# A change to a kernel

A Trainium2 kernel in Tile for eight cores. Each change is traced through the code before it is run; then its result is given, and at the end why.

## The inputs

From the reference program:

~~~python
kernel_name = 'mk_decoder_postln_d1_seqx_r8_688a04'
~~~

The reference program's inputs, by name, type and shape, before any split over the cores:

~~~text
x: bfloat16 [64, 64, 256]
ctx_2048: bfloat16 [64, 64, 256]
L0_attn_qn_g: bfloat16 [256]
L0_attn_qn_b: bfloat16 [256]
L0_attn_kvn_g: bfloat16 [256]
L0_attn_kvn_b: bfloat16 [256]
L0_attn_Wq: bfloat16 [256, 256]
L0_attn_bq: bfloat16 [256]
L0_attn_Wkv: bfloat16 [256, 512]
L0_attn_bkv: bfloat16 [512]
L0_attn_Wo: bfloat16 [256, 256]
L0_attn_bo: bfloat16 [256]
L0_attn_ln_g: bfloat16 [16]
L0_attn_ln_b: bfloat16 [16]
L0_xattn_w_in: bfloat16 [192, 64]
L0_xattn_b_in: bfloat16 [192]
L0_xattn_w_out: bfloat16 [64, 64]
L0_xattn_b_out: bfloat16 [64]
L0_xattn_w_ct: bfloat16 [64, 64]
L0_xattn_b_ct: bfloat16 [64]
L0_ffn_w_gate_up: bfloat16 [2048, 256]
L0_ffn_w_proj: bfloat16 [256, 1024]
~~~

## The kernel

This version passes the check below. Parts that the changes do not touch are left out, as marked.

~~~python
from contextlib import ExitStack
import ml_dtypes
import numpy as np
import concourse.bass as bass
import concourse.tile as tile
from concourse import mybir
ACT = mybir.ActivationFunctionType
ALU = mybir.AluOpType
AX = mybir.AxisListType
BF = mybir.dt.bfloat16
F32 = mybir.dt.float32
N_CORES = 8
def input_shard_spec():
    mesh = ("core_a", "core_b", "hbm")
    return {
        "x": (mesh, None, None),
        "ctx_2048": (mesh, None, None),
        "L0_ffn_w_gate_up": (mesh, None),
        "L0_ffn_w_proj": (None, mesh),
    }
def _consts():
    f = np.arange(128)
    pos = np.arange(64, dtype=np.float32)
    freqs = (np.arange(0, 16, 2, dtype=np.float32) / np.float32(16)) * np.float32(np.log(np.float32(30000.0)))
    ang = (pos[:, None] * freqs[None, :]).astype(np.float32)
    fr = (f % 16) // 2
    par = np.stack([((f % 32) // 16 == p).astype(np.float32) for p in range(2)], axis=1)
    quad = np.stack([((f % 32) // 8 == i).astype(np.float32) for i in range(4)], axis=1)
    f32 = np.concatenate([par, quad], axis=1).astype(np.float32)
    ident = np.eye(128)
    same = (f[:, None] // 16 == f[None, :] // 16).astype(np.float64)
    m = np.eye(128) - same / 16.0
    sw = np.zeros((128, 128))
# ... lines 34 to 48 left out
    q = np.arange(64)
    ge = (k[:, None] <= q[None, :]).astype(np.float64)
    le = (q[None, :] <= k[:, None]).astype(np.float64)
    lo = (f < 64)[:, None]
    on = np.ones((128, 64))
    band = np.stack([np.where(lo, on, ge), np.where(lo, le, on), np.where(lo, ge, le),
# ... lines 55 to 66 left out
    kk = np.arange(256)
    causq = np.where(f[:, None] % 64 >= np.arange(64)[None, :], 1.0, 0.0)
    bandq = np.stack([np.abs(f[:, None] + 128 * c - kk[None, :]) <= 64 for c in range(2)], axis=1).astype(np.float64)
    cg = np.concatenate([causq, bandq.reshape(128, 512)], axis=1)
    cg = np.concatenate([cg, (cg - 1.0) * 3e38], axis=1).astype(ml_dtypes.bfloat16)
    parts = [("ident", ident), ("cs", csb), ("mT", m.T), ("mswT", msw.T), ("varsel", varsel), ("rep", rep),
             ("sel", sel * (np.arange(128) < 32)[:, None, None]), ("causal", ge), ("osel", osel), ("band", band), ("oxat", oxat)]
    cols, off, mats = {}, 0, []
    for name, a in parts:
# ... lines 76 to 81 left out
    bf = np.concatenate(mats, axis=1).astype(ml_dtypes.bfloat16)
    return f32, bf, cg, cols
def kernel(tc, ins, outs):
    nc = tc.nc
# ... lines 86 to 99 left out
    ):
        def S():
            return psS.tile([128, 1024], F32, name="S", tag="S")
        def G():
            return psG.tile([128, 512], F32, name="G", tag="G")
        def O():
            return psO.tile([128, 512], F32, name="O", tag="O")
        def M(shape, dt=F32):
            return psM.tile(shape, dt, name="M", tag="M")
        onesf = cp.tile([128, 256], BF, name="ones")
        nc.vector.memset(onesf[:], 1.0)
        brow = cp.tile([128, 640], BF, name="brow")
        nc.vector.memset(brow[:].bitcast(F32), 0.0)
        r_bo = cp.tile([128, 256], BF, name="r_bo")
        nc.vector.memset(r_bo[:].bitcast(F32), 0.0)
        ones = onesf
        onec = cp.tile([128, 1], BF, name="onec")
        nc.vector.memset(onec[:], 1.0)
        epsc = cp.tile([128, 1], F32, name="epsc")
        nc.vector.memset(epsc[:], 1e-5)
        nhalf = cp.tile([128, 4], F32, name="nhalf")
        nc.vector.memset(nhalf[:], -0.5)
        dma = nc.sync.dma_start
        one = lambda ap: ap.rearrange("(o n) -> o n", o=1)
        xt = cp.tile([128, 4, 256], BF, name="xt")
        xv = ins["x"].rearrange("(t b) s d -> (b s) t d", b=2)
        dma(out=xt[:, 0:2, :], in_=xv[:, 0:2, :])
        cb = cp.tile([128, cb_np.shape[1]], BF, name="cb")
# ... lines 128 to 130 left out
        vec = cp.tile([14, 128], BF, name="vec")
# ... lines 132 to 137 left out
        wkv = cp.tile([128, 2, 512], BF, name="wkv")
        dma(out=wkv[:], in_=ins["L0_attn_Wkv"].rearrange("(c p) n -> p c n", c=2))
        wq = cp.tile([128, 2, 256], BF, name="wq")
        dma(out=wq[:], in_=ins["L0_attn_Wq"].rearrange("(c p) n -> p c n", c=2))
        dma(out=cb[:, c1:c2], in_=cb_d[:, c1:c2])
        gb16 = cp.tile([16, 2], BF, name="gb16")
        nc.gpsimd.dma_start(out=gb16[:, 0:1], in_=ins["L0_attn_ln_g"].rearrange("(n o) -> n o", o=1))
        nc.gpsimd.dma_start(out=gb16[:, 1:2], in_=ins["L0_attn_ln_b"].rearrange("(n o) -> n o", o=1))
        cf = cp.tile([128, cf_np.shape[1]], F32, name="cf")
# ... lines 147 to 149 left out
        bdn = cp.tile([64, 5, 64], BF, name="bdn")
# ... lines 151 to 157 left out
        wo = cp.tile([128, 2, 256], BF, name="wo")
        dma(out=wo[:], in_=ins["L0_attn_Wo"].rearrange("(c p) n -> p c n", c=2))
        wsh = cp.tile([128, 768], BF, name="wsh")
# ... lines 161 to 164 left out
        enc = cp.tile([128, 4, 256], BF, name="enc")
        dma(out=enc[:], in_=ins["ctx_2048"].rearrange("(t b) s d -> (b s) t d", b=2))
        C = lambda nm: cb[:, cols[nm][0]:cols[nm][1]]
# ... lines 168 to 179 left out
        r_bout = cp.tile([128, 128], BF, name="r_bout")
        nc.vector.memset(r_bout[:].bitcast(F32), 0.0)
        bx = cp.tile([128, 5, 2, 64], BF, name="bx")
        binq, bink, binv, bout, bctr = (bx[:, i].rearrange("p u f -> p (u f)") for i in range(5))
        def ln_stats(src_list, tag):
            n = len(src_list)
            st = sm.tile([128, n, 6], F32, name="st" + tag, tag="st" + tag)
            mv = sm.tile([128, n, 2], F32, name="mv" + tag, tag="mv" + tag)
            for i, s in enumerate(src_list):
                nc.vector.bn_stats(out=st[:, i, :], in_=s)
            for i, s in enumerate(src_list):
                nc.vector.bn_aggr(out=mv[:, i, :], in_=st[:, i, :])
            return mv
        def rstd_pool(var, n, eps, tag):
            ve = sm.tile([128, n], F32, name="ve" + tag, tag="ve" + tag)
            nc.gpsimd.tensor_scalar(out=ve[:], in0=var, scalar1=eps, scalar2=1.0, op0=ALU.add, op1=ALU.mult)
            rs = sm.tile([128, n], F32, name="rs" + tag, tag="rs" + tag)
            nc.gpsimd.tensor_tensor(out=rs[:], in0=ve[:], in1=nhalf[:, 0:n], op=ALU.pow)
            return rs
        def rstd_act(var, n, tag):
            ve = sm.tile([128, n], F32, name="ve" + tag, tag="ve" + tag)
            nc.scalar.activation(out=ve[:], in_=var, func=ACT.Ln, bias=epsc[:, 0:1])
            rs = sm.tile([128, n], F32, name="rs" + tag, tag="rs" + tag)
            nc.scalar.activation(out=rs[:], in_=ve[:], func=ACT.Exp, scale=-0.5)
            return rs
        def ln_apply(dst, src, tag, act=False):
            mv = ln_stats([src], tag)
            rs = rstd_act(mv[:, :, 1], 1, tag) if act else rstd_pool(mv[:, :, 1], 1, 1e-5, tag)
            return nc.vector.tensor_scalar(out=dst, in0=src, scalar1=mv[:, 0, 0:1], scalar2=rs[:, 0:1],
                                           op0=ALU.subtract, op1=ALU.mult)
        vself, vx = [], []
        for i in range(2):
            v = cp.tile([128, 2, 16, 32], BF, name=f"vself{i}")
            vself.append(v)
            v = cp.tile([128, 4, 16, 32], BF, name=f"vx{i}")
# ... lines 215 to 217 left out
        xn = cp.tile([128, 4, 256], BF, name="xn")
        x1 = cp.tile([128, 4, 256], BF, name="x1")
        x2 = cp.tile([128, 4, 256], BF, name="x2")
        vecT = cp.tile([128, 14], F32, name="vecT")
        vecb = cp.tile([128, 14], BF, name="vecb")
        gpar = cp.tile([128, 2, 2], F32, name="gpar")
        bdt = cp.tile([128, 5, 128], BF, name="bdt")
        nc.gpsimd.memset(bdt[:].bitcast(F32), 0.0)
        wqs = cp.tile([128, 2, 256], BF, name="wqs")
        wkvs = cp.tile([128, 2, 512], BF, name="wkvs")
        marks = {}
        wrm = psO.tile([128, 512], F32, name="O", tag="O")
        def warm(rhs, n):
            w = int(rhs.shape[-1])
            for _ in range(n):
                nc.tensor.matmul(wrm[:, 0:w], lhsT=onesf[:, 0:128], rhs=rhs, start=True, stop=True)
        def setup_vec():
            pv = M([128, 14], BF)
            nc.tensor.transpose(pv[:], vec[:], ident[0:14, 0:14])
            nc.vector.tensor_copy(out=vecT[:], in_=pv[:])
            nc.vector.tensor_copy(out=vecb[:], in_=pv[:])
            for c in range(2):
                nc.vector.tensor_scalar(out=wkvs[:, c, :], in0=wkv[:, c, :], scalar1=vecT[:, 4 + c:5 + c], scalar2=None,
                                        op0=ALU.mult)
            for c in range(2):
                nc.vector.tensor_scalar(out=wqs[:, c, :], in0=wq[:, c, :], scalar1=vecT[:, c:c + 1], scalar2=None,
                                        op0=ALU.mult)
        bcol = cp.tile([128, 6], BF, name="bcol")
        def setup_bias():
            pr = M([128, 6])
            nc.tensor.matmul(pr[:], lhsT=ident, rhs=vecb[:, 8:14], start=True, stop=False, skip_group_check=True)
            for j in (2, 3, 4, 5, 0, 1):
                w, v, fs = (wq, 2, 128 * j) if j < 2 else (wkv, 6, 128 * j - 256)
                for c in range(2):
                    nc.tensor.matmul(pr[:, j:j + 1], lhsT=w[:, c, fs:fs + 128], rhs=vecb[:, v + c:v + c + 1], start=False,
                                     stop=(j == 1 and c == 1), skip_group_check=True)
            nc.vector.tensor_copy(out=bcol[:], in_=pr[:])
        def setup_bo():
            pr = M([128, 256])
            for c in range(2):
                nc.tensor.matmul(pr[0:1, :], lhsT=bcol[:, 4 + c:5 + c], rhs=wo[:, c, :], start=(c == 0), stop=False)
            nc.tensor.matmul(pr[0:1, :], lhsT=onec[:], rhs=brow[:, 384:640], start=False, stop=True)
            nc.scalar.copy(out=r_bo[0:1, :], in_=pr[0:1, :])
        def setup_gb():
            pg = M([128, 2])
            nc.tensor.matmul(pg[:], lhsT=rep[0:16, :], rhs=gb16[:], start=True, stop=True)
            gbv = cp.tile([128, 2], F32, name="gbv")
            nc.vector.tensor_copy(out=gbv[:], in_=pg[:])
            g2b = cp.tile([128, 2], F32, name="g2b")
            nc.vector.tensor_scalar(out=g2b[:], in0=gbv[:], scalar1=gbv[:, 0:1], scalar2=None, op0=ALU.mult)
            for p in range(2):
                nc.vector.tensor_scalar(out=gpar[:, p, :], in0=g2b[:], scalar1=parm[:, p:p + 1], scalar2=None, op0=ALU.mult)
        state = {}
        chk = cp.tile([128, 8], F32, name="chk")
        cgt = cp.tile([128, 1152], BF, name="cgt")
        def check(c, z, rz):
            junk = wk.tile([128, 256], BF, name="junk")
            nc.vector.scalar_tensor_tensor(out=junk[:], in0=z, scalar=1.0, in1=rz, op0=ALU.mult, op1=ALU.mult,
                                           accum_out=chk[:, c:c + 1])
        wall = cp.tile([128, 8, 768], BF, name="wall")
        def weights():
            w3 = wsh[:].rearrange("p (g e) -> p g e", e=64)
            gs = cp.tile([128, 12], F32, name="gs")
            for e in range(3):
                nc.vector.tensor_reduce(out=gs[:, 4 * e:4 * e + 4], in_=w3[:, 4 * e:4 * e + 4], axis=AX.X, op=ALU.add,
                                        apply_absolute_value=True)
            gsb = cp.tile([128, 12], BF, name="gsb")
            nc.vector.tensor_scalar(out=gsb[:], in0=gs[:], scalar1=1.0 / 64.0, scalar2=None, op0=ALU.mult)
            nc.vector.tensor_scalar(out=gsb[:], in0=gsb[:], scalar1=1e-8, scalar2=None, op0=ALU.max)
            gt = cp.tile([128, 2, 12], F32, name="gt")
            nc.vector.tensor_scalar(out=gt[:, 0, :], in0=gsb[:], scalar1=257.0 / 512.0, scalar2=None, op0=ALU.mult)
            nc.vector.tensor_scalar(out=gt[:, 1, :], in0=gsb[:], scalar1=-257.0 / 512.0, scalar2=None, op0=ALU.mult)
            bc12 = lambda ap: ap.rearrange("p (g o) -> p g o", o=1).broadcast_to([128, 12, 64])
            qa = cp.tile([128, 12, 64], BF, name="qa")
            qb = cp.tile([128, 12, 64], BF, name="qb")
            state["w"] = (w3, gt, gsb, qa, qb)
        def weights_q(e):
            w3, gt, gsb, qa, qb = state["w"]
            if True:
                g_ = slice(4 * e, 4 * e + 4)
                bc4 = lambda ap: ap[:, g_].rearrange("p (g o) -> p g o", o=1).broadcast_to([128, 4, 64])
                nc.vector.tensor_tensor(out=qa[:, g_], in0=w3[:, g_], in1=bc4(gt[:, 0, :]), op=ALU.is_gt)
                nc.vector.tensor_tensor(out=qb[:, g_], in0=w3[:, g_], in1=bc4(gt[:, 1, :]), op=ALU.is_lt)
                nc.gpsimd.tensor_tensor(out=qa[:, g_], in0=qa[:, g_], in1=qb[:, g_], op=ALU.subtract)
                nc.gpsimd.tensor_tensor(out=qa[:, g_], in0=qa[:, g_], in1=bc4(gsb[:]), op=ALU.mult)
            state["qf"] = qa[:].rearrange("p g e -> p (g e)")
        def weights_send():
            qf = state["qf"]
            pw = M([128, 768], BF)
            for rt in range(2):
                for c in range(2):
                    nc.tensor.transpose(pw[:, c * 256 + rt * 128:c * 256 + rt * 128 + 128],
                                        qf[:, rt * 256 + c * 128:rt * 256 + c * 128 + 128], ident)
            for dt in range(2):
                nc.tensor.transpose(pw[:, 512 + dt * 128:640 + dt * 128], qf[:, 512 + dt * 128:640 + dt * 128], ident)
            wmine = cp.tile([128, 768], BF, name="wmine")
            nc.scalar.copy(out=wmine[:], in_=pw[:])
            with tc.collective(replica_groups=[list(range(8))], shared_outs=[wall[:]], sems=1) as cc:
                (recv,) = cc.sems
                cc.remote_dma_broadcast_einops(wall[:], wmine[:], remote_sem=recv, repeat="R p f -> S p R f")
                cc.wait_inc(recv, 16, acquire=[wall[:]])
        def setup_x():
            pb = M([128, 5, 64])
            for j in range(5):
                for u in range(2):
                    if j < 4:
                        nc.tensor.matmul(pb[64 * u:64 * u + 64, j, :], lhsT=bdn[:, j, :], rhs=ident[0:64, 0:64],
                                         start=True, stop=True)
                    else:
                        nc.tensor.matmul(pb[64 * u:64 * u + 64, j, :], lhsT=ident[0:64, 0:64], rhs=bdn[:, j, :],
                                         start=True, stop=True)
            for u in range(2):
                pr = slice(64 * u, 64 * u + 64)
                nc.scalar.copy(out=bdt[pr, :, pr], in_=pb[pr, :, :])
            for u in range(2):
                nc.gpsimd.tensor_copy(out=bx[:, :, u, :], in_=brow[:, 0:320].rearrange("p (j f) -> p j f", j=5))
        def setup_bout():
            pv_ = M([128, 1])
            nc.tensor.matmul(pv_[:], lhsT=binv, rhs=onec[:], start=True, stop=True)
            bvc = cp.tile([128, 1], BF, name="bvc")
            nc.vector.tensor_copy(out=bvc[:], in_=pv_[:])
            pb2 = M([128, 128])
            nc.tensor.matmul(pb2[0:1, :], lhsT=bvc[:], rhs=bdt[:, 3, :], start=True, stop=False)
            nc.tensor.matmul(pb2[0:1, :], lhsT=onec[:], rhs=bout, start=False, stop=True)
            nc.vector.tensor_copy(out=r_bout[0:1, :], in_=pb2[0:1, :])
        def softmax_rows(sc, n, w, mul, neg, scale):
            v = lambda tl: tl[:].rearrange("p (h k) -> p h k", k=w)
            b = lambda st: st[:].rearrange("p (h o) -> p h o", o=1).broadcast_to([128, n, w])
            s_ = wk.tile([128, 1024], F32, name="gs_", bufs=1)
            mx = sm.tile([128, n], F32, name=f"gm{n}")
            pb = wk.tile([128, 1024], BF, name="gp_", bufs=1)
            nc.vector.tensor_tensor(out=mul.tshape(s_), in0=mul.tshape(sc), in1=mul(), op=ALU.mult)
            nc.vector.tensor_tensor(out=mul.tshape(s_), in0=mul.tshape(s_), in1=neg(), op=ALU.add)
            nc.vector.tensor_reduce(out=mx[:], in_=v(s_), axis=AX.X, op=ALU.max)
            nc.vector.tensor_tensor(out=v(s_), in0=v(s_), in1=b(mx), op=ALU.subtract)
            nc.scalar.activation(out=s_[:], in_=s_[:], func=ACT.Exp, scale=scale)
            nc.vector.tensor_reduce(out=mx[:], in_=v(s_), axis=AX.X, op=ALU.add)
            nc.vector.reciprocal(out=mx[:], in_=mx[:])
            nc.vector.tensor_tensor(out=v(pb), in0=v(s_), in1=b(mx), op=ALU.mult)
            return pb
        class Mask:
            def __init__(self, ap, tshape):
                self.ap, self.tshape = ap, tshape
            def __call__(self):
                return self.ap
        def self_scores_safe(P, qk, qm):
            g64 = lambda tl: tl[:].rearrange("p (h k) -> p h k", k=64)
            cq = lambda o: cgt[:, o:o + 64].rearrange("p (o k) -> p o k", o=1).broadcast_to([128, 16, 64])
            sc = S()
            for rp in range(2):
                for r in range(2):
                    rr = slice(64 * rp + 32 * r, 64 * rp + 32 * r + 32)
                    for j in range(2):
                        for a in range(2):
                            c0 = 512 * r + 64 * (4 * rp + 2 * j + a)
                            for b in range(2):
                                ts = slice(64 * b, 64 * b + 64)
                                nc.tensor.matmul(sc[64 * b:64 * b + 64, c0:c0 + 64], lhsT=qm[rr, j, a, ts],
                                                 rhs=qk[rr, 2 + j, ts], start=True, stop=True)
            pb = softmax_rows(sc, 16, 64, Mask(cq(0), g64), Mask(cq(576), g64), 0.25)
            st = S()
            for h in range(16):
                for b in range(2):
                    bs = slice(64 * b, 64 * b + 64)
                    nc.tensor.matmul(st[bs, 64 * h:64 * h + 64], lhsT=pb[bs, 64 * h:64 * h + 64], rhs=ident[bs, bs],
                                     start=True, stop=True)
            for r in range(2):
                nc.vector.tensor_copy(out=P[:].rearrange("p (rp r) n -> p rp r n", r=2)[:, :, r, :],
                                      in_=st[:, 512 * r:512 * r + 512].rearrange("p (rp n) -> p rp n", rp=2))
        def x_score_safe(t, k):
            qks, qm, vs, Ps = state[t]
            i, n = k // 2, k % 2
            g4 = lambda tl: tl[:].rearrange("p (g n) -> p g n", g=2)
            bq = lambda o: cgt[:, o:o + 512].rearrange("p (o n) -> p o n", o=1).broadcast_to([128, 2, 512])
            sc = S()
            for qd in range(2):
                rr = slice(64 * n + 32 * qd, 64 * n + 32 * qd + 32)
                for c in range(2):
                    b = 512 * qd + 256 * c
                    nc.tensor.matmul(sc[:, b:b + 256], lhsT=qm[rr, i, 128 * c:128 * c + 128], rhs=qks[rr, 1, :],
                                     start=True, stop=True)
            pb = softmax_rows(sc, 4, 256, Mask(bq(64), g4), Mask(bq(640), g4), 8.0 ** -0.5)
            st = S()
            for qd in range(2):
                for hi, blocks in ((0, ((0, 0), (0, 1), (2, 1), (2, 2), (2, 3))), (1, ((1, 0), (1, 1), (1, 2), (3, 2), (3, 3)))):
                    for s, (kb, q) in enumerate(blocks):
                        nc.tensor.matmul(st[64 * hi:64 * hi + 64, 512 * qd + 64 * s:512 * qd + 64 * s + 64],
                                         lhsT=pb[:, 512 * qd + 256 * (q // 2) + 64 * kb:512 * qd + 256 * (q // 2) + 64 * kb + 64],
                                         rhs=ident[:, 64 * (q % 2):64 * (q % 2) + 64], start=True, stop=True)
            P = wk.tile([128, 2, 320], BF, name="Px", tag="Px", bufs=10)
            nc.vector.tensor_copy(out=P[:], in_=st[:].rearrange("p (g n) -> p g n", g=2)[:, :, 0:320])
            Ps[k] = P
        def self_gen(t, safe=False):
            def bank():
                if t > 0 or safe:
                    return G()[:]
                return S()[:, 0:512]
            mv = ln_stats([xt[:, t, :]], "0")
            rs = rstd_act(mv[:, :, 1], 1, "0") if t < 2 else rstd_pool(mv[:, :, 1], 1, 1e-5, "0")
            nc.vector.tensor_scalar(out=xn[:, t, :], in0=xt[:, t, :], scalar1=mv[:, 0, 0:1],
                                    scalar2=rs[:, 0:1], op0=ALU.subtract, op1=ALU.mult)
            yield
            pt = M([128, 2, 128], BF)
            for c in range(2):
                nc.tensor.transpose(pt[:, c, :], xn[:, t, c * 128:(c + 1) * 128], ident)
            xT = wk.tile([128, 2, 128], BF, name="xT")
            (nc.scalar.copy if t < 2 else nc.vector.tensor_copy)(out=xT[:], in_=pt[:])
            msq = sm.tile([128, 1], F32, name="msq")
            nc.vector.scalar_tensor_tensor(out=msq[:], in0=mv[:, :, 0], scalar=mv[:, 0, 0:1], in1=mv[:, :, 1], op0=ALU.mult,
                                           op1=ALU.add)
            nc.vector.tensor_scalar(out=msq[:], in0=msq[:], scalar1=1e-24, scalar2=6.4e6, op0=ALU.max, op1=ALU.mult)
            erc = sm.tile([128, 1], BF, name="erc")
            nc.vector.reciprocal(out=erc[:], in_=msq[:])
            yield
            p = bank()
            p4 = p.rearrange("p (j n) -> p j n", j=4)
            for j in (2, 3, 0, 1):
                w, fs = (wqs, 128 * j) if j < 2 else (wkvs, 128 * j - 256)
                for c in range(2):
                    nc.tensor.matmul(p4[:, j, :], lhsT=w[:, c, fs:fs + 128], rhs=xT[:, c, :], start=(j == 2 and c == 0),
                                     stop=False, skip_group_check=True)
            nc.tensor.matmul(p4, lhsT=ident, rhs=bcol[:, 0:4].rearrange("p (j o) -> p j o", o=1).broadcast_to([128, 4, 128]),
                             start=False, stop=True, skip_group_check=True)
            qb_ = wk.tile([128, 512], BF, name="qb_")
            nc.scalar.copy(out=qb_[:], in_=p)
            rc = wk.tile([128, 512], BF, name="rc")
            rsn = wk.tile([128, 512], BF, name="rsn")
            bct = lambda ap: ap.rearrange("p (o s) -> p o s", o=1).broadcast_to([128, 8, 64])
            v3 = lambda ap: ap.rearrange("p (o s) -> p o s", s=64)
            nc.vector.tensor_tensor(out=v3(rc[:]), in0=v3(qb_[:]), in1=bct(cosT), op=ALU.mult)
            eng = nc.vector
            eng.tensor_tensor(out=v3(rsn[:]), in0=v3(qb_[:]), in1=bct(sinT), op=ALU.mult)
            vs = vself[t % 2]
            pvv = M([128, 256])
            for c in range(2):
                nc.tensor.matmul(pvv[:], lhsT=xT[:, c, :], rhs=wkvs[:, c, 256:512], start=(c == 0), stop=(c == 1))
            for u in range(2):
                ps_ = slice(64 * u, 64 * u + 64)
                dst = vs[ps_, u].rearrange("p h c -> p (h c)").rearrange("p (n c) -> p n c", c=64)
                f = dst[:, :, 0:16]
                dst = bass.AP(f.tensor, f.offset, [list(f.ap[0]), [64, 8], [48, 2], [1, 16]])
                nc.scalar.copy(out=dst, in_=pvv[ps_].rearrange("p (n a d) -> p n a d", a=2, d=16))
            yield
            cps = bank()
            nc.tensor.matmul(cps, lhsT=mT, rhs=rc[:], start=True, stop=False)
            nc.tensor.matmul(cps, lhsT=mswT, rhs=rsn[:], start=False, stop=True)
            csb = wk.tile([128, 4, 128], BF, name="csb")
            csq = wk.tile([128, 4, 128], BF, name="csq")
            nc.scalar.copy(out=csb[:].rearrange("p j n -> p (j n)"), in_=cps)
            eng = nc.vector
            eng.tensor_tensor(out=csq[:], in0=csb[:], in1=csb[:], op=ALU.mult)
            yield
            pvar = M([128, 128])
            for j in range(4):
                nc.tensor.matmul(pvar[:], lhsT=varsel[:, j, :], rhs=csq[:, j, :], start=(j == 0), stop=False)
            nc.tensor.matmul(pvar[:], lhsT=erc[:].broadcast_to([128, 128]), rhs=ident, start=False, stop=True)
            lnv = sm.tile([128, 128], F32, name="lnv")
            nc.scalar.activation(out=lnv[:], in_=pvar[:], func=ACT.Ln)
            rst = sm.tile([128, 128], BF, name="rst")
            nc.scalar.activation(out=rst[:], in_=lnv[:], func=ACT.Exp, scale=-0.5)
            yield
            qk = wk.tile([128, 4, 128], BF, name="qk")
            qm = wk.tile([128, 2, 2, 128], BF, name="qm")
            p = bank()
            for j in range(4):
                nc.tensor.matmul(p[:, 128 * j:128 * j + 128], lhsT=sel[:, j, :], rhs=rst[:], start=True, stop=True)
            nc.vector.tensor_tensor(out=qk[:], in0=csb[:], in1=p.rearrange("p (j n) -> p j n", j=4), op=ALU.mult)
            for par in range(2):
                eng = nc.vector
                eng.tensor_scalar(out=qm[:, :, par, :], in0=qk[:, 0:2, :], scalar1=gpar[:, par, 0:1],
                                  scalar2=gpar[:, par, 1:2], op0=ALU.mult, op1=ALU.add)
            yield
            P = wk.tile([128, 4, 256], BF, name="P")
            if safe:
                self_scores_safe(P, qk, qm)
            for rp in range(0 if safe else 2):
                sc = S()
                for j in range(2):
                    for r in range(2):
                        rr = slice(64 * rp + 32 * r, 64 * rp + 32 * r + 32)
                        for b in range(2):
                            ts = slice(64 * b, 64 * b + 64)
                            nc.tensor.matmul(sc[64 * b:64 * b + 64, 512 * r + 128 * j:512 * r + 128 * j + 128],
                                             lhsT=qk[rr, 2 + j, ts], rhs=qm[rr, j, :, ts], start=True, stop=True)
                pp = P[:, 2 * rp:2 * rp + 2, :]
                nc.scalar.activation(out=pp, in_=sc[:].rearrange("p (r n) -> p r n", r=2)[:, :, 0:256], func=ACT.Exp, scale=0.25)
                p3 = pp.rearrange("p r (o q) -> p (r o) q", q=64)
                marks[t, "mask"] = nc.vector.tensor_tensor(out=p3, in0=p3,
                                        in1=causal.rearrange("p (o q) -> p o q", o=1).broadcast_to([128, 8, 64]),
                                        op=ALU.mult)
            yield
            P6 = P[:].rearrange("p r (j a q) -> p r j a q", j=2, a=2)
            zo = bank()
            o4 = zo[:, 0:256].rearrange("p (j b q) -> p j b q", j=2, b=2)
            z4 = zo[:, 256:512].rearrange("p (j b q) -> p j b q", j=2, b=2)
            for b in range(2):
                for a in range(2):
# ... lines 515 to 525 left out
            lnz = wk.tile([128, 256], F32, name="lnz")
            nc.scalar.activation(out=lnz[:], in_=zo[:, 256:512], func=ACT.Ln)
            rz = wk.tile([128, 256], F32, name="rz")
            nc.scalar.activation(out=rz[:], in_=lnz[:], func=ACT.Exp, scale=-1.0)
            aT = wk.tile([128, 2, 128], BF, name="aT")
# ... lines 531 to 541 left out
        def x_prep(t):
# ... lines 543 to 547 left out
            qks = wk.tile([128, 2, 256], BF, name="qks")
            nc.scalar.copy(out=qks[:], in_=pqk[:])
            qm = wk.tile([128, 4, 256], BF, name="xqm")
            for i in range(4):
                if i < 3 or t == 0:
                    nc.vector.tensor_scalar(out=qm[:, i, :], in0=qks[:, 0, :], scalar1=quadm[:, i:i + 1], scalar2=None,
                                            op0=ALU.mult)
                else:
# ... lines 556 to 563 left out
            def put(p0, p1, g0, s0, n):
                f = fl[p0:p1, g0:g0 + n]
                dst = bass.AP(f.tensor, f.offset, [list(f.ap[0]), [128, n], [40, 4], [1, 8]])
                nc.scalar.copy(out=dst, in_=src[p0:p1, s0:s0 + n])
            put(0, 128, 0, 0, 8)
            put(0, 64, 8, 4, 4)
            put(64, 128, 12, 0, 4)
            state[t] = (qks, qm, vs, [None] * 8)
        def x_score(t, k):
            qks, qm, vs, Ps = state[t]
            i, n = k // 2, k % 2
            sc = S()
            for qd in range(2):
                rr = slice(64 * n + 32 * qd, 64 * n + 32 * qd + 32)
                b = 512 * qd
                kb = lambda k_: qks[rr, 1, 64 * k_:64 * k_ + 64]
                nc.tensor.matmul(sc[0:64, b + 128:b + 320], lhsT=kb(2), rhs=qm[rr, i, 64:256], start=True, stop=True)
                nc.tensor.matmul(sc[64:128, b:b + 192], lhsT=kb(1), rhs=qm[rr, i, 0:192], start=True, stop=True)
                nc.tensor.matmul(sc[0:64, b:b + 128], lhsT=kb(0), rhs=qm[rr, i, 0:128], start=True, stop=True)
                nc.tensor.matmul(sc[64:128, b + 192:b + 320], lhsT=kb(3), rhs=qm[rr, i, 128:256], start=True, stop=True)
            P = wk.tile([128, 2, 320], BF, name="Px", tag="Px", bufs=10)
            nc.scalar.activation(out=P[:], in_=sc[:].rearrange("p (g n) -> p g n", g=2)[:, :, 0:320], func=ACT.Exp,
                                 scale=8.0 ** -0.5)
            pv4 = P[:].rearrange("p g (s q) -> p g s q", q=64)
            eng = nc.gpsimd if t > 0 and k % 2 == 1 and k < 7 else nc.vector
            state[t, "mask"] = eng.tensor_tensor(out=pv4, in0=pv4,
                                    in1=band.rearrange("p (o s) q -> p o s q", o=1).broadcast_to([128, 2, 5, 64]),
                                    op=ALU.mult)
            Ps[k] = P
        AVSEQ = [(0, 0, 128, 0, 0, 128), (1, 192, 320, 0, 128, 256), (2, 128, 192, 1, 64, 128), (3, 128, 192, 2, 128, 192)]
        def x_av(t, i):
# ... lines 595 to 598 left out
            for den in range(2):
                base = 256 * den
                for s, (va, a, b, vo, qa, qb) in enumerate(AVSEQ):
                    for n in range(2):
                        for qd in range(2):
                            g = 2 * n + qd
                            P = Ps[2 * i + n]
# ... lines 606 to 609 left out
        def x_post_a(t, safe=False):
            o = state[t, "o"]
            rz = wk.tile([128, 256], F32, name="rzx")
            lnz = wk.tile([128, 256], F32, name="lnzx")
            nc.scalar.activation(out=lnz[:], in_=o[:, 256:512], func=ACT.Ln)
            state[t, "rz"] = nc.scalar.activation(out=rz[:], in_=lnz[:], func=ACT.Exp, scale=-1.0)
            oT = wk.tile([128, 256], BF, name="oT")
            nc.vector.tensor_tensor(out=oT[:], in0=o[:, 0:256], in1=rz[:], op=ALU.mult)
            state[t, "oT"] = oT
            if not safe:
                check(4 + t, o[:, 256:512], rz[:])
        def x_post_b(t):
            pw_ = M([128, 256])
            nc.tensor.matmul(pw_[:], lhsT=r_bout[:], rhs=ones[:], start=True, stop=False)
            nc.tensor.matmul(pw_[:], lhsT=bdt[:, 3, :], rhs=state[t, "oT"][:], start=False, stop=True)
            y = wk.tile([128, 256], BF, name="y")
            nc.vector.scalar_tensor_tensor(out=y[:], in0=pw_[:], scalar=0.0, in1=enc[:, t, :], op0=ALU.max, op1=ALU.mult)
            state[t, "y"] = y
        def x_post_c(t):
            pc = M([128, 256])
            nc.tensor.matmul(pc[:], lhsT=ident, rhs=x1[:, t, :], start=True, stop=False)
            nc.tensor.matmul(pc[:], lhsT=bctr, rhs=ones[:], start=False, stop=False)
            nc.tensor.matmul(pc[:], lhsT=bdt[:, 4, :], rhs=state[t, "y"][:], start=False, stop=True)
            ln_apply(x2[:, t, :], pc[:], "2", act=(t < 3))
        ov = out.rearrange("b s d -> (b s) d").rearrange("(r t p) d -> t p r d", r=8, t=4)
        EPS = float(np.finfo(np.float32).eps)
        UNITS = {"a": (0, 1), "b": (2,), "c": (3,)}
        fin, every = {}, {}
        for key, tiles in UNITS.items():
            w = 256 * len(tiles) + (2 if key == "c" else 0)
            fin[key] = cp.tile([128, w], BF, name="fin" + key)
            every[key] = cp.tile([128, 8, w], BF, name="every" + key)
        def ffn_in(key):
            tiles = UNITS[key]
            n = len(tiles)
            pt2 = M([128, 2, 128 * n], BF)
            for u, t in enumerate(tiles):
                for c in range(2):
                    nc.tensor.transpose(pt2[:, c, 128 * u:128 * u + 128], x2[:, t, 128 * c:128 * c + 128], ident)
            x2T = wk.tile([128, 2, 128 * n], BF, name=f"x2T{n}")
            nc.vector.tensor_copy(out=x2T[:], in_=pt2[:])
            hh = wk.tile([128, 8, 128 * n], BF, name=f"hh{n}")
            hs = wk.tile([128, 8, 128 * n], BF, name=f"hs{n}")
            state[key] = (tiles, x2T, hh, hs)
        def gu_mm(dst, x2T, n, base, hts):
            w = 128 * n
            for k, ht in enumerate(hts):
                for c in range(2):
                    off = c * 256 + (ht % 2) * 128
                    nc.tensor.matmul(dst[:, w * k:w * k + w], lhsT=wall[:, base + ht // 2, off:off + 128],
                                     rhs=x2T[:, c, :], start=(c == 0), stop=(c == 1))
        def ffn_early(key, g):
            tiles, x2T, hh, hs = state[key]
            if g == 0:
                state[key, "gate"] = wk.tile([128, 4, 512], BF, name="gate", bufs=1)
                state[key, "up"] = wk.tile([128, 4, 512], BF, name="up", bufs=1)
            pg_ = G()
            gu_mm(pg_[:], x2T, 2, 0, (2 * g, 2 * g + 1))
            nc.scalar.copy(out=state[key, "gate"][:, g, :], in_=pg_[:])
            pu_ = M([128, 512])
            gu_mm(pu_[:], x2T, 2, 4, (2 * g, 2 * g + 1))
            nc.vector.tensor_copy(out=state[key, "up"][:, g, :], in_=pu_[:])
        def ffn_early_act(key):
            tiles, x2T, hh, hs = state[key]
            for g in range(4):
                sg = wk.tile([128, 512], BF, name="sg", bufs=4)
                nc.scalar.activation(out=sg[:], in_=state[key, "gate"][:, g, :], func=ACT.Silu)
                hv = hh[:, 2 * g:2 * g + 2, :].rearrange("p k n -> p (k n)")
                nc.vector.tensor_tensor(out=hv, in0=sg[:], in1=state[key, "up"][:, g, :], op=ALU.mult)
        def ffn_early_sq(key):
            tiles, x2T, hh, hs = state[key]
            for g in range(4):
                hv = hh[:, 2 * g:2 * g + 2, :].rearrange("p k n -> p (k n)")
                hq = hs[:, 2 * g:2 * g + 2, :].rearrange("p k n -> p (k n)")
                if g == 0:
                    nc.gpsimd.tensor_tensor(out=hq, in0=hv, in1=hv, op=ALU.mult)
                else:
                    nc.scalar.activation(out=hq, in_=hv, func=ACT.Square)
        def ffn_tile(key, g):
            tiles, x2T, hh, hs = state[key]
            pgu = S()
            hts = range(4 * g, 4 * g + 4)
            gu_mm(pgu[:, 0:512], x2T, 1, 0, hts)
            gu_mm(pgu[:, 512:1024], x2T, 1, 4, hts)
            sg = wk.tile([128, 512], BF, name="sg", bufs=4)
            nc.scalar.activation(out=sg[:], in_=pgu[:, 0:512], func=ACT.Silu)
            hv = hh[:, 4 * g:4 * g + 4, :].rearrange("p k n -> p (k n)")
            hq = hs[:, 4 * g:4 * g + 4, :].rearrange("p k n -> p (k n)")
            nc.vector.tensor_tensor(out=hv, in0=sg[:], in1=pgu[:, 512:1024], op=ALU.mult)
            nc.scalar.activation(out=hq, in_=hv, func=ACT.Square)
        def ffn_sq(key):
# ... lines 701 to 707 left out
            ms = sm.tile([128, 2], F32, name="ms")
            nc.vector.tensor_scalar(out=ms[:, 0:n], in0=ps_[:, 0:n], scalar1=1.0 / 1024.0, scalar2=EPS,
                                    op0=ALU.mult, op1=ALU.add)
            inv = sm.tile([128, 2], F32, name="inv")
            nc.gpsimd.tensor_tensor(out=inv[:, 0:n], in0=ms[:, 0:n], in1=nhalf[:, 0:n], op=ALU.pow)
            state[key, "inv"] = inv
        def ffn_out(key):
# ... lines 715 to 724 left out
            for u, t in enumerate(tiles):
                yy = wk.tile([128, 256], F32, name="yy")
                nc.vector.scalar_tensor_tensor(out=yy[:], in0=pps[u][:, 0:256], scalar=inv[:, u:u + 1], in1=x2[:, t, :],
                                               op0=ALU.mult, op1=ALU.add)
                ln_apply(fin[key][:, 256 * u:256 * u + 256], yy[:], "3")
        def ffn_send(key, cc, sem):
            cc.remote_dma_broadcast_einops(every[key][:], fin[key][:], remote_sem=sem, repeat="R p f -> S p R f")
            cc.wait_inc(sem, 16, acquire=[every[key][:]])
            for u, t in enumerate(UNITS[key]):
                for q in range(2):
                    ps = slice(64 * q, 64 * q + 64)
                    nc.sync.dma_start(out=ov[t][ps], in_=every[key][ps, :, 256 * u:256 * u + 256])
        def step(g):
            try:
                next(g)
                return True
            except StopIteration:
                return False
        sg_ = [self_gen(t) for t in range(4)]
        with tc.manual_schedule(engines={mybir.EngineType.PE}):
            step(sg_[0])
            warm(onesf[:], 18)
            setup_vec()
            step(sg_[0])
            setup_bias()
            warm(onesf[:], 2)
            step(sg_[1])
            step(sg_[0])
            setup_gb()
            step(sg_[1])
            warm(onesf[:], 3)
            step(sg_[0])
            step(sg_[1])
            step(sg_[0])
            setup_x()
            warm(onesf[:], 2)
            step(sg_[0])
            step(sg_[1])
            warm(onesf[:], 4)
            step(sg_[0])
            with tc.issue_after(marks[0, "mask"].ins):
                weights()
            setup_bo()
            step(sg_[1])
            step(sg_[0])
            step(sg_[1])
            step(sg_[2])
            setup_bout()
            warm(onesf[:], 2)
            step(sg_[0])
            step(sg_[2])
            warm(onesf[:], 6)
            x_prep(0)
            def sa(t):
                if t < 4:
                    step(sg_[t])
            opened = ExitStack()
            def cc_send(key):
                if key == "a":
                    state["cc"] = opened.enter_context(tc.collective(
                        replica_groups=[list(range(8))], shared_outs=[e[:] for e in every.values()], sems=3))
                ffn_send(key, state["cc"], state["cc"].sems["abc".index(key)])
            for t in range(4):
                for i in range(4):
                    x_score(t, 2 * i)
                    x_score(t, 2 * i + 1)
                    if t == 3:
                        if i == 0:
                            ffn_in("a")
                        else:
                            ffn_early("a", i - 1)
                    elif i < 2:
                        sa(t + 2)
                    elif i == 2:
                        sa(t + 1)
                    else:
                        x_prep(t + 1)
                    if i > 0:
                        x_av(t, i - 1)
                    elif t > 0:
                        x_av(t - 1, 3)
                        x_post_a(t - 1)
                    if t > 0 and i == 1:
                        x_post_b(t - 1)
                    if t > 0 and i == 2:
                        x_post_c(t - 1)
                    if t < 3:
                        if i < 2:
                            sa(t + 1)
                        else:
                            sa(t + 2)
                    if t == 0 and i > 0:
                        with tc.issue_after(state[t, "mask"].ins):
                            weights_q(i - 1)
                    if i == 3 and t < 2:
                        sa(t + 3)
                        sa(t + 3)
                    if t == 1 and i == 1:
                        weights_send()
            ffn_early("a", 3)
            x_av(3, 3)
            x_post_a(3)
            with tc.issue_after(state[3, "rz"].ins):
                ffn_early_act("a")
            ffn_in("b")
            x_post_b(3)
            ffn_tile("b", 0)
            ffn_tile("b", 1)
            with tc.high_priority():
                x_post_c(3)
            ffn_early_sq("a")
        with tc.manual_schedule(engines={mybir.EngineType.PE, mybir.EngineType.Pool}):
            ffn_out("a")
            dev = sm.tile([128, 8], F32, name="dev")
            nc.vector.tensor_scalar(out=dev[:], in0=chk[:], scalar1=-256.0, scalar2=None, op0=ALU.add)
            nc.vector.tensor_tensor(out=dev[:], in0=dev[:], in1=dev[:], op=ALU.mult)
            nc.vector.tensor_scalar(out=dev[:], in0=dev[:], scalar1=1.0 / 16.0, scalar2=None, op0=ALU.is_lt)
            okr = sm.tile([128, 1], F32, name="okr")
            nc.vector.tensor_reduce(out=okr[:], in_=dev[:], axis=AX.X, op=ALU.min)
            nc.vector.tensor_copy(out=fin["c"][:, 256:258], in_=okr[:].broadcast_to([128, 2]))
            ffn_in("c")
            ffn_tile("c", 0)
            ffn_tile("c", 1)
            cc_send("a")
            ffn_out("b")
            cc_send("b")
            ffn_out("c")
            cc_send("c")
            opened.close()
            okm = sm.tile([128, 1], BF, name="okm")
            nc.vector.tensor_reduce(out=okm[:], in_=every["c"][:, :, 256], axis=AX.X, op=ALU.min)
            pf = M([1, 1])
            nc.tensor.matmul(pf[:], lhsT=okm[:], rhs=onec[:], start=True, stop=True)
            fi = sm.tile([1, 1], mybir.dt.int32, name="fi")
            nc.vector.tensor_scalar(out=fi[:], in0=pf[:], scalar1=127.5, scalar2=None, op0=ALU.is_lt)
            rv = nc.values_load(fi[0:1, 0:1], min_val=0, max_val=1)
            with tc.If(rv > 0):
                nc.sync.dma_start(out=cgt[:], in_=cg_d[:, :])
                for t in range(4):
                    for _ in self_gen(t, safe=True):
                        pass
                    x_prep(t)
                    for k in range(8):
                        x_score_safe(t, k)
                    for i in range(4):
                        x_av(t, i)
                    x_post_a(t, safe=True)
                    x_post_b(t)
                    x_post_c(t)
                for key in "abc":
                    ffn_in(key)
                    if key == "a":
                        for g in range(4):
                            ffn_early(key, g)
                        ffn_early_act(key)
                        ffn_early_sq(key)
                    else:
                        ffn_tile(key, 0)
                        ffn_tile(key, 1)
                    ffn_out(key)
                with tc.collective(replica_groups=[list(range(8))], shared_outs=[e[:] for e in every.values()], sems=3) as cc:
                    for k, key in enumerate("abc"):
                        ffn_send(key, cc, cc.sems[k])
~~~

## The check

Each version is built for the chip and then run in the instruction-level simulator with its race detector on. The run must end, and the outputs must be finite and agree with the reference within bounds. A version can fail by a data race, a semaphore race, a deadlock, NaN or inf, wrong values, a read of memory that it has not written, or a refusal by the build. The simulator fills memory that was never written with NaN and refuses most reads of bytes that still belong to an earlier tile. Tile gives a tile its slot at its first write; tiles of one tag take their slots in the order in which the code first writes them, while other ready work may be reordered; a deadlock over slots is found when the kernel is built.

## Change 1, to the kernel above

~~~diff
--- before.py
+++ after.py
@@ -856,7 +856,7 @@
             pf = M([1, 1])
             nc.tensor.matmul(pf[:], lhsT=okm[:], rhs=onec[:], start=True, stop=True)
             fi = sm.tile([1, 1], mybir.dt.int32, name="fi")
-            nc.vector.tensor_scalar(out=fi[:], in0=pf[:], scalar1=127.5, scalar2=None, op0=ALU.is_lt)
+            nc.vector.tensor_scalar(out=fi[:], in0=pf[:], scalar1=1000.0, scalar2=None, op0=ALU.is_lt)
             rv = nc.values_load(fi[0:1, 0:1], min_val=0, max_val=1)
             with tc.If(rv > 0):
                 nc.sync.dma_start(out=cgt[:], in_=cg_d[:, :])
~~~

### Trace

1. The diff has one hunk and one altered operand: `scalar1=127.5` becomes `scalar1=1000.0` in the VectorE compare that writes `fi`. Its input is `pf`, a `[1, 1]` fp32 PSUM tile. No tile, tag, shape, semaphore or index changes. `fi` decides whether `with tc.If(rv > 0)` runs.

2. Value of `fi`. `dev` is an `is_lt` result, 0 or 1. `okr` is its min, copied to `fin["c"][:, 256:258]`. After the exchange `okm` is the min over eight ranks, so `pf` sums 128 values of 0 or 1 and is at most 128. 128 < 127.5 is false; 128 < 1000 is true. `fi` is now always 1, inside `min_val=0, max_val=1`, and the fallback always runs. An fp32 immediate is legal, and `pf` remains the only PSUM input.

3. Do all cores branch alike? Every core holds the same eight flag columns in `every["c"][:, :, 256]`, and `pf` cannot reach 1000 on any. All enter, so no core waits in the second collective for an absent peer.

4. Build. The block's instructions were already traced and its slots allocated in the passing version, and only an immediate differs. A slot cycle cannot be new; run-time faults in the block can.

5. Mask data. `cgt` is loaded by the first DMA in the block. Its width is 64 + 512 = 576, doubled to 1152, equal to the tile. Offsets 0, 64, 576, 640 select the causal mask, band mask and their two penalties; the last ends at 640 + 512 = 1152. The penalty is -3e38, finite in bf16. `s * 0 + -3e38`, less a moderate row max, stays finite, and Exp gives 0. Each causal or band row has an allowed key, so the sum is at least about 1 and `reciprocal` sees no zero.

6. `self_scores_safe` layout. Column `512 * r + 64 * (4 * rp + 2 * j + a)`: first 0, middle (r=0, rp=1, j=0, a=0) 256, last 512 + 448 = 960, ending at 1024. All 1024 columns and both partition halves are written. The transposing matmul keeps the column block, and the copy maps r and rp to `P` row `2*rp+r`, column `128j+64a+q`, as the fast path lays it out.

7. Do two row tiles meet in a bank? For r=0, rp=0 reads rows 0–31 and rp=1 rows 64–95, both writing bank 0 of `sc` at the same quadrants. The Trainium skill's PSUM page says different row tiles in one bank × quadrant collide when simultaneous. Between them stand the eight r=1 matmuls on rows 32–63, in bank 1; those eight share one row group. The TensorE page states that matmuls start and end in program order. Each pair of r=1 column tiles takes turns on the same row group, so the last r=0, rp=0 matmul has several N=64 streams behind it before rp=1 starts. Real overlap looks unlikely, but no semaphore separates them; a detector judging by row tile alone would object. This stays a residual risk.

8. `st` there: b=0 uses rows 0–63 and output partitions 0–63, b=1 the upper halves. Their quadrants differ, and the row-tile collision that the page measured is within one bank × quadrant.

9. `x_score_safe`. Within a call n is fixed; qd chooses both row tile and bank. Each `sc` column 0..1023 is written. In `st`, five blocks per half fill 0:320, and only 0:320 is copied, so no unwritten PSUM is read. Blocks (0,0),(0,1),(2,1),(2,2),(2,3) and (1,0),(1,1),(1,2),(3,2),(3,3) match the fast score's ranges.

10. Later stages. The probabilities are already normalised, so the denominator matmul gives about 1; Ln and Exp(-1) leave about 1. Values agree with the fast path up to bf16 rounding. Bodies of `x_av`, `x_prep`, `ffn_out`, `ffn_sq`, `_consts` and part of `self_gen` are left out.

11. FFN and resend. `wall` persists. Key a gets four `ffn_early` calls, keys b and c two `ffn_tile` calls, covering all eight hidden tiles. Rewriting `fin` and `every` while earlier sends or output DMAs use them: both are declared tiles, the second collective lists `every` in `shared_outs`, and each wait uses its own `cc.sems[k]` with `acquire`. Output DMAs follow that acquire; overwritten `every` must await their first reads.

12. Forecast. The change forces a complete second computation that reproduces the same result. The riskiest access is the rp=0/rp=1 shared bank in `self_scores_safe`, separated by the r=1 matmuls under program-order execution. No printed line makes it overlap, so passing is more likely.

Verdict before the run: it passes the check (chance of passing: 67 in 100).

### Result

The version failed with a data race.

~~~text
concourse.bass_interp.WorkerRaceCondition: Worker process crashed during simulation: 1 (exit code 1), 2 (exit code 1), 3 (exit code 1), 4 (exit code 1), 5 (exit code 1), 6 (exit code 1), 7 (exit code 1), 8 (exit code 1)
Worker 1 raised bass_rust.PsumBankConflict: PSUM bank conflict (core 0): PE WRITE(S_2470) and the earlier PE WRITE(S_2470) both use PSUM bank 0, partitions 0-31, and nothing orders them: the earlier instruction is PE instruction #2908 and engine PE is only synchronized with PE instructions through #2894. PSUM collision: two Tensor Engine matmuls from different row tiles (stationary operands at SBUF partitions 0 and 64, tiling mode 32x64) write the same PSUM bank quadrant (partitions 0-63 and 0-63) without ordering. The PE array runs different row tiles of one tiling mode concurrently; on trn2  [cut]
Prior Instruction I-2477 :  PE Matmult out=[dt.float32@S_2470_set+192:[[1024, 64], [1, 64]]] in=[dt.bfloat16@qk_2459_set+384:[[512, 32], [1, 64]], dt.bfloat16@qm_2460_set+384:[[512, 32], [1, 64]]] start_tensor_calc=True stop_tensor_calc=True tile_size=(32, 64) tile_position=(0, 0) ldweights=False  layer=timed_kernel
Current Instruction I-2487 :  PE Matmult out=[dt.float32@S_2470_set+256:[[1024, 64], [1, 64]]] in=[dt.bfloat16@qk_2459_set+33024:[[512, 32], [1, 64]], dt.bfloat16@qm_2460_set+32768:[[512, 32], [1, 64]]] start_tensor_calc=True stop_tensor_calc=True tile_size=(32, 64) tile_position=(64, 0) ldweights=False  layer=timed_kernel
Prior Instruction Traceback:
File "kernel.py", line 864, in kernel
for _ in self_gen(t, safe=True):
File "kernel.py", line 492, in self_gen
self_scores_safe(P, qk, qm)
File "kernel.py", line 375, in self_scores_safe
nc.tensor.matmul(sc[64 * b:64 * b + 64, c0:c0 + 64], lhsT=qm[rr, j, a, ts],
Current Instruc
~~~

## Trying a fix

Step 7 found this fault. I-2477, writing S_2470+192 at tile_position (0, 0), is its rp=0 side; I-2487, writing +256 at (64, 0), is its rp=1 side. Both use bank 0; PE is synchronized only through #2894, before #2908. A repair can put a semaphore-backed dependency or separate banks between them.

~~~diff
--- before.py
+++ after.py
@@ -341,8 +341,9 @@
             nc.tensor.matmul(pb2[0:1, :], lhsT=onec[:], rhs=bout, start=False, stop=True)
             nc.vector.tensor_copy(out=r_bout[0:1, :], in_=pb2[0:1, :])
-        def softmax_rows(sc, n, w, mul, neg, scale):
+        def softmax_rows(sc, n, w, mul, neg, scale, s_=None):
             v = lambda tl: tl[:].rearrange("p (h k) -> p h k", k=w)
             b = lambda st: st[:].rearrange("p (h o) -> p h o", o=1).broadcast_to([128, n, w])
-            s_ = wk.tile([128, 1024], F32, name="gs_", bufs=1)
+            if s_ is None:
+                s_ = wk.tile([128, 1024], F32, name="gs_", tag="gs_", bufs=1)
             mx = sm.tile([128, n], F32, name=f"gm{n}")
             pb = wk.tile([128, 1024], BF, name="gp_", bufs=1)
@@ -364,16 +365,19 @@
             g64 = lambda tl: tl[:].rearrange("p (h k) -> p h k", k=64)
             cq = lambda o: cgt[:, o:o + 64].rearrange("p (o k) -> p o k", o=1).broadcast_to([128, 16, 64])
-            sc = S()
+            raw = wk.tile([128, 1024], F32, name="gs_", tag="gs_", bufs=1)
             for rp in range(2):
+                sc = S()
                 for r in range(2):
                     rr = slice(64 * rp + 32 * r, 64 * rp + 32 * r + 32)
                     for j in range(2):
                         for a in range(2):
-                            c0 = 512 * r + 64 * (4 * rp + 2 * j + a)
+                            c0 = 512 * r + 64 * (2 * j + a)
                             for b in range(2):
                                 ts = slice(64 * b, 64 * b + 64)
                                 nc.tensor.matmul(sc[64 * b:64 * b + 64, c0:c0 + 64], lhsT=qm[rr, j, a, ts],
                                                  rhs=qk[rr, 2 + j, ts], start=True, stop=True)
-            pb = softmax_rows(sc, 16, 64, Mask(cq(0), g64), Mask(cq(576), g64), 0.25)
+                nc.vector.tensor_copy(out=raw[:].rearrange("p (r n) -> p r n", r=2)[:, :, 256 * rp:256 * rp + 256],
+                                      in_=sc[:].rearrange("p (r n) -> p r n", r=2)[:, :, 0:256])
+            pb = softmax_rows(raw, 16, 64, Mask(cq(0), g64), Mask(cq(576), g64), 0.25, s_=raw)
             st = S()
             for h in range(16):
~~~

Each rp gets its own S tile, so each bank of a tile takes one row tile; any slot reuse waits for the VectorE copy. The copies place rp at column 256 * rp of each half, the former fp32 layout, in the existing gs_ slot, so no SBUF is added. Remaining risks are the changed slot order and a second fault later in the fallback or its exchange, never executed before. Passing is somewhat likelier than not. Chance of passing: 72 in 100.

The patched version passed the check.

The run confirms the cure: the fallback still always executes at 1000.0, and its score matmuls and exchange pass, in the simulator only, not on a chip. Each bank of a score tile now holds one row tile. The price is two VectorE copies per `self_scores_safe` call, which the mask multiply awaits, and one more `S()` allocation. `x_score_safe` needs no such mend: `n` is fixed there and `qd` picks the bank.

## Why change 1 failed

The rule is in the message and the Trainium skill's PSUM page: different row tiles must not write one bank × quadrant at once, and software must order them. The page measured error 1004 or wrong sums for real overlaps; whether these two overlap on a chip, with nine matmuls between, is not settled. Before the change, 127.5 kept `fi` at 0 in the check, so the block was skipped.

The trace in hindsight. Step 7 found the exact pair, then dismissed it: "the last r=0, rp=0 matmul has several N=64 streams behind it before rp=1 starts". Distance in the queue was taken for ordering. Starting and finishing in program order does not keep two matmuls apart in time; the TensorE page itself says different row tiles run concurrently. "Takes turns on the same row group" is also unsupported for the two column tiles, since that page has column tiles running concurrently too. The step even noted that "a detector judging by row tile alone would object", and the check has such a detector.

Step 12 repeated the error with "separated by the r=1 matmuls under program-order execution".

In the printed code, the fast path takes a new `S()` for each rp, which `self_scores_safe` did not.

Step 11 argued about reusing `every`; the patched version, still at 1000.0, passes in the simulator.

To carry over. When a change makes a formerly skipped branch run, list the row tile (start partition of the stationary operand) behind every matmul write to each PSUM bank and quadrant. Two different row tiles of one tiling mode there need a real wait, an explicit drain, or separate banks or quadrants, since intervening matmuls are no wait.
